# A change to a kernel

A Trainium2 kernel in raw Bass. Each change is traced through the code before it is run; then its result is given, and at the end why.

## The inputs

From the reference program:

~~~python
kernel_name = 'mk_recurrent_d4_jaxref_r8_c3e849'
~~~

The reference program's inputs, by name, type and shape:

~~~text
L0_attn_hidden_states: float32 [16, 256, 128]
L0_attn_alpha: float32 [1, 1, 128]
L0_attn_fc_w: float32 [128, 128]
L0_attn_fc_b: float32 [128]
L0_attn_fc_r_w: float32 [128, 128]
L0_attn_fc_r_b: float32 [128]
L0_attn_fc_i_w: float32 [128, 128]
L0_attn_fc_i_b: float32 [128]
L0_attn_fc_gate_w: float32 [128, 128]
L0_attn_fc_gate_b: float32 [128]
L0_attn_norm_w: float32 [128]
L0_attn_norm2_w: float32 [128]
L0_attn_mlp_gate_w: float32 [384, 128]
L0_attn_mlp_gate_b: float32 [384]
L0_attn_mlp_fc_w: float32 [384, 128]
L0_attn_mlp_fc_b: float32 [384]
L0_attn_out_w: float32 [128, 384]
L0_attn_out_b: float32 [128]
L0_ffn_wqkv: float32 [2, 128, 1536]
L0_ffn_q_scale: float32 [2, 64]
L0_ffn_k_scale: float32 [2, 64]
L0_ffn_wo: float32 [2, 512, 128]
L0_ffn_ln_g: float32 [2, 128]
L0_ffn_ln_b: float32 [2, 128]
L0_ffn_w1: float32 [2, 128, 682]
L0_ffn_b1: float32 [2, 682]
L0_ffn_w2: float32 [2, 341, 128]
L0_ffn_b2: float32 [2, 128]
L1_attn_w_attn: float32 [384, 128]
L1_attn_w_proj: float32 [128, 128]
L1_ffn_Wg: float32 [128, 8]
L1_ffn_bg: float32 [8]
L1_ffn_W1: float32 [8, 128, 512]
L1_ffn_b1: float32 [8, 512]
L1_ffn_W2: float32 [8, 512, 128]
L1_ffn_b2: float32 [8, 128]
L2_attn_Wqa: float32 [128, 64]
L2_attn_Wqb: float32 [64, 128]
L2_attn_Wkva: float32 [128, 32]
L2_attn_Wkvb: float32 [32, 64]
L2_attn_Wout: float32 [128, 128]
L2_attn_bout: float32 [128]
L2_ffn_W1: float32 [512, 128]
L2_ffn_b1: float32 [512]
L2_ffn_W2: float32 [128, 512]
L2_ffn_b2: float32 [128]
L3_attn_W_kv: float32 [128, 32]
L3_attn_g_kv: float32 [32]
L3_attn_W_kdec: float32 [32, 128]
L3_attn_W_vdec: float32 [32, 128]
L3_attn_W_q: float32 [128, 64]
L3_attn_W_qdec: float32 [64, 128]
L3_attn_W_krope: float32 [128, 512]
L3_attn_W_qrope: float32 [64, 512]
L3_attn_W_o: float32 [128, 128]
L3_ffn_w_freq_real: float32 [128, 128]
L3_ffn_w_freq_imag: float32 [128, 128]
L3_ffn_bias: float32 [128]
~~~

## The kernel

This version passes the check below. Parts that the changes do not touch are left out, as marked.

~~~python
from contextlib import ExitStack
import numpy as np
import concourse.bass as bass
from concourse import mybir
ALU = mybir.AluOpType
ACT = mybir.ActivationFunctionType
AX = mybir.AxisListType
F32 = mybir.dt.float32
BF16 = mybir.dt.bfloat16
I32, U32 = mybir.dt.int32, mybir.dt.uint32
P = 128
B, L = 16, 256
# ... lines 13 to 16 left out
H16, D8 = 16, 8
GW = 64
KEY_LAG, VALUE_LAG = 4, 6
# ... lines 20 to 25 left out
NEXP, EH = 8, 512
BIG = -1e30
CREDIT = 3
def const_cast():
# ... lines 30 to 40 left out
    parts = [("ident", ident), ("causal_q", causal), ("causal_k", causal.T), ("local_q0", local_q0),
# ... lines 42 to 49 left out
def const_local_rope():
    half = np.arange(0, D64, 2, dtype=np.float32)
# ... lines 52 to 60 left out
def const_rope8():
# ... lines 62 to 64 left out
    cos, sin = np.cos(fr)[:, d // 2].T, np.sin(fr)[:, d // 2].T
    return [("cos", cos), ("sin", np.where(d % 2 == 0, -1.0, 1.0)[:, None] * sin)]
def const_rope32():
    inv = np.float32(1.0) / np.float32(10000.0) ** (np.arange(0, 32, 2, dtype=np.float32) / np.float32(32))
    fr = np.outer(np.arange(L, dtype=np.float32), inv).astype(np.float32).astype(np.float64)
    cos, sin = [], []
# ... lines 71 to 91 left out
def widths(parts):
    at, where = 0, {}
# ... lines 94 to 97 left out
CAST = widths([(n, a.shape[1]) for n, a in const_cast()])
# ... lines 99 to 115 left out
def pack(tile, where):
    def part(name, lo=0, n=None, rows=P):
        at, width = where[name]
# ... lines 119 to 123 left out
def at_least(eng, sem, value):
    if isinstance(value, int) and value <= 0:
        return
    eng.wait_ge(sem, value)
# ... lines 128 to 134 left out
def layer_norm(k, call, src, dst, shift=False, affine=None, gate=None):
# ... lines 136 to 138 left out
    with ExitStack() as ctx:
# ... lines 140 to 144 left out
        if shift or gate is not None:
            @block.gpsimd
            def _(pool):
# ... lines 148 to 151 left out
                for t in range(NT):
                    if shift:
                        pool.wait_ge(s.ln_free, base + t + 1)
                        nc.gpsimd.tensor_copy(hs[0:64, t % U, :], src[0:64, cols(t)]).then_inc(s.ln_copied, 1)
# ... lines 156 to 177 left out
        def _(act):
            if gate is not None:
                for t in range(NT):
                    nc.scalar.activation(k.Y[:, cols(t)], k.Y[:, cols(t)], ACT.Silu).then_inc(s.silu, 1)
# ... lines 182 to 225 left out
def rms_norm(k, call, src, dst, weight, rows=P, mean="mean", before=None):
# ... lines 227 to 229 left out
    with ExitStack() as ctx:
# ... lines 231 to 264 left out
        def _(dve):
            nc.vector.tensor_scalar(wh[0:rows, :], weight, -0.5, None, ALU.mult).then_inc(s.rms_weight, 1)
            dve.wait_ge(s.rms_weight, call + 1)
# ... lines 268 to 360 left out
def recurrent_mixer(k, w, work):
    nc, s = k.nc, k.s
    XN, S, Y = k.XN, k.S, k.Y
# ... lines 364 to 367 left out
    sp = outer.enter_context(nc.sbuf_tensor("mix_sp", [P, 6], F32))
# ... lines 369 to 409 left out
    with outer as ctx:
# ... lines 411 to 433 left out
        def _(pool):
            for c in range(NC):
                cols = slice(c * 2 * TILE, (c + 1) * 2 * TILE)
                pool.wait_ge(s.decay, c + 1)
                nc.gpsimd.tensor_tensor(a2[:, c, :], R[:, cols], R[:, cols], ALU.mult).then_inc(s.decay2, 1)
            for t in range(NT):
                cols = slice(t * TILE, (t + 1) * TILE)
                pool.wait_ge(s.gated, t + 1)
                nc.gpsimd.tensor_tensor(Uv[:, cols], Uv[:, cols], XN[:, cols], ALU.add).then_inc(s.hs2, 1)
        @block.vector
        def _(dve):
            for c in range(NC):
                cols = slice(c * 2 * TILE, (c + 1) * 2 * TILE)
# ... lines 447 to 454 left out
            for t in range(NT):
                cols = slice(t * TILE, (t + 1) * TILE)
# ... lines 457 to 473 left out
def done(i, lag):
    return min(max(i - lag + 1, 0), B) if isinstance(i, int) else i - lag + 1
def live(i, lag):
    return not isinstance(i, int) or 0 <= i - lag < B
# ... lines 478 to 480 left out
LA_VALUE_LAG, LA_RING = 1, 2
LA_SCALED_FIRST = 2
LA_MAX_AT = 6
POOL_SCALED = [(1, 0, 0), (1, 1, 1), (1, 2, 0), (1, 3, 1), (0, 0, 0), (0, 1, 1)]
def local_attention(k, layer, w, rope, X0, Yd):
    nc, s, ps = k.nc, k.s, k.ps
    row0 = layer * B
    W65 = D64 + 1
    NS = 3
    NPOOL = len(POOL_SCALED)
    with ExitStack() as ctx:
        sb = lambda n, shape, dt=F32: ctx.enter_context(nc.sbuf_tensor(f"la{layer}_{n}", shape, dt))
# ... lines 493 to 501 left out
        ta = sb("ta", [P, 2, 2 * L])
        tb = sb("tb", [P, 2, 2 * L])
# ... lines 504 to 513 left out
        def scaled(n, g, j, e):
            part, chunk = placed(j, e)
            src = slice(32 * j, 32 * j + 32)
            to = QK[part:part + 32, n, g, :, :].rearrange("p (c a) t -> p c a t", a=2)[:, :, chunk, :]
            return to, rn[src, 2 * g:2 * g + 2, :], tc[src, g, :, e, :]
        @block.gpsimd
        def _(pool):
# ... lines 521 to 525 left out
            def step(i, n):
                b = row0 + i
                for x in range(H8):
                    if live(i, 0) and x == 0:
                        at_least(pool, s.la_vprod, 2 * (b - NS + 1) if live(i, NS) else 0)
                        nc.gpsimd.tensor_copy(hs[0:64, n, :], X0[0:64, bass.ds(i * L, L)]).then_inc(s.la_shifted, 1)
                        pool.wait_ge(s.la_shifted, 2 * b + 1)
                        nc.gpsimd.tensor_copy(hs[64:128, n, 1:L], X0[64:128, bass.ds(i * L, L - 1)]
# ... lines 534 to 542 left out
                    if live(i, 1) and x in (2, 3):
# ... lines 544 to 549 left out
                        for m in range(first, first + NPOOL // 2):
                            to, norm, src = scaled((n - 1) % NS, *POOL_SCALED[m])
                            nc.gpsimd.tensor_tensor(to, norm, src, ALU.mult).then_inc(s.la_qkp, 1)
                            pool.wait_ge(s.la_qkp, NPOOL * (b - 1) + m + 1)
                    if live(i, 0) and x in LA_PRODUCTS:
# ... lines 555 to 558 left out
                        nc.gpsimd.tensor_tensor(tc[:, p // 2, p % 2, :, :].rearrange("p e t -> p (e t)"), ta[:, p % 2, :],
                                                tb[:, p % 2, :], ALU.add).then_inc(s.la_rotated, 1)
            rows_pipeline(pool, step, 4, NS)
        @block.tensor
        def _(pe):
# ... lines 564 to 581 left out
            def head(n, h):
                part, chunk = placed(h % 4, 0)
                at = h // 4 * 2 + chunk
                return QK[part:part + 64, n, 0, at, :], QK[part:part + 64, n, 1, at, :]
# ... lines 586 to 631 left out
            def turn(i, half):
                b = row0 + i - 4
                pe.wait_ge(s.la_divided, 4 * b + 2 * (half + 1))
                bank6_read(i)
                at_least(pe, s.la_turned, 2 * b + half)
                pe.nop(nofuse=True)
                for c in range(2):
                    for q in range(2):
                        at = c * L + q * P
                        m = nc.tensor.transpose(ps[:, 6, at:at + P], ot[:, q, 2 * half + c, :], k.cf("identf"))
# ... lines 642 to 654 left out
            def step(i, n):
                for x in range(H8):
                    if live(i, 0) and x in LA_PRODUCTS:
                        product(i, n, LA_PRODUCTS[x])
                    row = 1 if x >= LA_MAX_AT else 2
                    if live(i, row):
                        maxima(i - row, (n - row) % NS, (x - LA_MAX_AT) % H8)
# ... lines 662 to 665 left out
                    row = 3 if x >= LA_VALUE_LAG else 4
                    if live(i, row):
                        values(i - row, (n - row) % NS, (x - LA_VALUE_LAG) % H8)
# ... lines 669 to 680 left out
        def _(act):
            act.wait_ge(s.la_init, 3 * (layer + 1))
            def step(i, n):
                b = row0 + i
                for x in range(H8):
# ... lines 686 to 696 left out
                    if live(i, 2) and x == 6:
# ... lines 698 to 700 left out
                        nc.scalar.copy(mT[:, (n - 2) % NS, :], ps[:, 6, 0:L]).then_inc(s.la_mt, 1)
# ... lines 702 to 708 left out
                    if live(i, 1) and x in (1, 2):
# ... lines 710 to 712 left out
                        nc.scalar.copy(V[:, (n - 1) % NS, x - 1, :, 0:D64], ps[:, 1 + x, :].rearrange("p (h d) -> p h d", d=D64)
                                       ).then_inc(s.la_vread, 1)
                    if live(i, 4) and x in (2, 3):
# ... lines 716 to 718 left out
                        nc.scalar.copy(oT[:, c:c + 2, :].rearrange("p c t -> p (c t)"), ps[:, 6, :]
# ... lines 720 to 722 left out
        def _(dve):
            for g, (c, si, one, two) in enumerate((("qc", "qs", "q1", "q2"), ("kc", "ks", "k1", "k2"))):
                nc.vector.tensor_scalar(tab[:, g, 0, :], rope(c), w(one), None, ALU.mult)
                nc.vector.tensor_scalar(tab[:, g, 1, :], rope(c), w(two), None, ALU.mult)
                nc.vector.tensor_scalar(tab[:, g, 2, :], rope(si), w(two), -1.0, ALU.mult, ALU.mult)
# ... lines 728 to 731 left out
            def rotate(i, p):
# ... lines 733 to 736 left out
                nc.vector.tensor_tensor(ta[:, p % 2, :], ps[:, p % 2, :], flat(tab[:, g, 0:2, :]), ALU.mult)
                nc.vector.tensor_tensor(tb[:, p % 2, 0:L], ps[:, p % 2, L:2 * L], tab[:, g, 2, :], ALU.mult)
                nc.vector.tensor_tensor(tb[:, p % 2, L:2 * L], ps[:, p % 2, 0:L], tab[:, g, 3, :], ALU.mult
# ... lines 740 to 751 left out
            def step(i, n):
                b = row0 + i
                for x in range(H8):
# ... lines 755 to 763 left out
                    if live(i, 4) and x == 5:
                        dve.wait_ge(s.la_out, b - 3)
                        nc.vector.tensor_tensor(Yd[:, bass.ds((i - 4) * L, L)], ps[:, 6, 0:L], X0[:, bass.ds((i - 4) * L, L)],
                                                ALU.add).then_inc(s.la_stored, 1)
                    row = 1 if x >= LA_MAX_AT else 2
                    h = (x - LA_MAX_AT) % H8
                    if live(i, row):
                        r = b - row
# ... lines 772 to 792 left out
                    if live(i, 1) and x in (2, 3):
                        half = own[:LA_SCALED_FIRST] if x == 2 else own[LA_SCALED_FIRST:]
# ... lines 795 to 799 left out
                        for g, j, e in half:
                            to, norm, src = scaled((n - 1) % NS, g, j, e)
                            m = nc.vector.tensor_tensor(to, norm, src, ALU.mult)
# ... lines 803 to 805 left out
def attention(k, call, slots, stack_dt, scale, rounds, value_from, value_w, out_w, out_b, make):
    nc, s, ps = k.nc, k.s, k.ps
    row0 = call * B
    rd0 = k.rounds
    sd0 = k.stack_dmas
    with ExitStack() as ctx:
        sb = lambda n, shape, dt=F32: ctx.enter_context(nc.sbuf_tensor(f"at{call}_{n}", shape, dt))
        a = Core()
        a.value_from = value_from
        a.row0, a.rd0, a.slots = row0, rd0, slots
        a.value_row = 1 if slots > 2 else 2
        xv = sb("xv", [a.value_from[0], slots, L])
        a.Qs = sb("qs", [P, slots, H16 * L], stack_dt)
        a.Ks = sb("ks", [P, slots, H16 * L], stack_dt)
        V = sb("v", [P, slots, 2, 2, 8 * GW + GW])
        nm = sb("nm", [P, 2, H16])
        nb = sb("nb", [P, 2, H16], BF16)
# ... lines 823 to 825 left out
        raw = sb("raw", [P, 2 * L])
        sums = sb("sums", [P, L])
        oT = sb("oT", [P, L])
        def heads(n, q, parity, half):
            lo = 4 * GW * parity + GW // 2 * half
# ... lines 831 to 833 left out
        hq = H16 // quarters
        nst = len(a.stack_loads(0, 0)) * quarters
        k.rounds += rounds * B
        k.stack_dmas += nst * B
# ... lines 838 to 843 stand in the diff
                def load(g):
                    r, nr = i - a.load_row, (n - a.load_row) % slots
                    b = row0 + r
                    if not live(i, a.load_row):
                        return
                    if g == 0:
                        sp.wait_ge(s.at_scratch, 32 * (b + 1))
                        sp.nop(nofuse=True)
                    at_least(sp, s.at_stacked, 16 * (sd0 + nst * r + nst // quarters * g))
                    sp.nop(nofuse=True)
                    if live(i, a.load_row + slots):
                        at_least(sp, s.at_keyed, H16 * (b - slots) + hq * (g + 1))
                        sp.nop(nofuse=True)
                    for dst, src in a.stack_loads(nr, g):
                        sp.dma_start(dst, src).then_inc(s.at_stacked, 16)
                for g in range(quarters // 2):
                    load(g)
                if live(i, 0):
# ... lines 862 to 866 left out
                    for dst, src in a.scratch_stores(n):
                        sp.dma_start(dst, src).then_inc(s.at_scratch, 16)
                for g in range(quarters // 2, quarters):
                    load(g)
# ... lines 871 to 876 stand in the diff
            for n in range(slots):
                for q in range(2):
                    for parity in range(2):
                        m = nc.gpsimd.memset(heads(n, q, parity, 1 - parity), 1.0)
            m.then_inc(s.at_init, 1)
            def step(i, n):
                b = row0 + i
                for x in range(H16):
                    if live(i, 0):
                        a.pool_round(pool, i, n, x)
                    if live(i, 4) and x == VALUE_LAG + 4:
                        pool.wait_ge(s.at_rec, b - 3)
                        at_least(pool, s.at_out, b - 4)
                        for g in range(4):
                            r = slice(32 * g, 32 * g + 32)
                            nc.gpsimd.tensor_tensor(oT[r, :], raw[r, g % 2 * L:(g % 2 + 1) * L], sums[r, :], ALU.mult
                                                    ).then_inc(s.at_divided, 1)
                            pool.wait_ge(s.at_divided, 4 * (b - 4) + g + 1)
                r = i + 1 - a.value_row
                if live(i, a.value_row - 1):
                    if live(i, a.value_row - 1 + slots):
                        at_least(pool, s.at_vprod, row0 + r - slots + 1)
                    nc.gpsimd.tensor_copy(xv[:, (n + 1 - a.value_row) % slots, :],
                                          value_from[1][0:value_from[0], bass.ds(r * L, L)]).then_inc(s.at_fetched, 1)
# ... lines 901 to 909 stand in the diff
                at_least(pe, s.at_vread, row0 + done(i - 1, a.value_row))
                at_least(pe, s.at_stored, row0 + done(i - 1, 4))
                pe.nop(nofuse=True)
                for q in range(2):
                    m = nc.tensor.transpose(ps[:, 1, q * P:(q + 1) * P], m2[:, q, :], k.cf("identf"))
                m.then_inc(s.at_shift, 1)
            def value_rows(i, n):
                pe.wait_ge(s.at_fetched, row0 + done(i, a.value_row))
# ... lines 918 to 923 left out
            def output(i):
                pe.wait_ge(s.at_divided, 4 * (row0 + i - 3))
                at_least(pe, s.at_vread, row0 + done(i, a.value_row))
# ... lines 927 to 929 left out
            def maxima(i, n, h):
                u = H16 * (row0 + i) + h
# ... lines 932 to 934 left out
                q, kk = a.Qs[:, n, h * L:(h + 1) * L], a.Ks[:, n, h * L:(h + 1) * L]
# ... lines 936 to 941 left out
            def keyed(i, n, h):
                u = H16 * (row0 + i) + h
# ... lines 944 to 946 left out
                q, kk = a.Qs[:, n, h * L:(h + 1) * L], a.Ks[:, n, h * L:(h + 1) * L]
# ... lines 948 to 950 left out
                nc.tensor.matmul(o[:, 0:128], k.cb("ident"), k.cb("causal_k"), start=False, stop=False)
                nc.tensor.matmul(o[:, 0:256], sel, mT[:, n, 0:256], start=False, stop=True)
                nc.tensor.matmul(o[:, 256:384], kk[:, 128:256], q[:, 128:256], start=True, stop=False)
                nc.tensor.matmul(o[:, 256:384], k.cb("ident"), k.cb("causal_k"), start=False, stop=False)
# ... lines 955 to 962 stand in the diff
                o = ps[row:row + GW, 7, g % 2 * L:(g % 2 + 1) * L]
                w = pr[:, h % RING, :]
                nc.tensor.matmul(o, V[:, n, 0, g // 2, lo:lo + GW], w[:, 0:L], start=(j == 0), stop=False)
                nc.tensor.matmul(o[:, P:L], V[:, n, 1, g // 2, lo:lo + GW], w[:, L:L + P], start=False, stop=(j == 3)
                                 ).then_inc(s.at_attended, 1)
            def step(i, n):
                for x in range(H16):
                    if live(i, 0) and x % ROUND == 0 and x // ROUND < rounds:
# ... lines 971 to 975 left out
                    for stage, lag in ((keyed, KEY_LAG), (values, VALUE_LAG)):
                        row = 3 + (x < lag)
                        if live(i, row):
                            stage(i - row, (n - row) % slots, (x - lag) % H16)
                    if live(i, a.value_row) and x == 7:
                        value_rows(i, (n - a.value_row) % slots)
                    if live(i, 4) and x == 14:
                        output(i)
# ... lines 984 to 997 stand in the diff
                        u = H16 * (b - row) + h
                        act.wait_ge(s.at_keyed, u + 1)
                        at_least(act, s.at_attended, u - RING + 1)
                        nc.scalar.activation(pr[:, h % RING, :], ps[:, 4 + h % 2, 0:384], ACT.Exp, scale=scale
                                             ).then_inc(s.at_prob, 1)
                    if live(i, 0):
                        a.act_round(act, i, n, x)
                    if live(i, 3) and x == 1:
                        act.wait_ge(s.at_shift, b - 2)
                        if live(i, 3 + slots):
# ... lines 1008 to 1019 stand in the diff
                        for q in range(2):
                            made = ps[:, 1, q * P:(q + 1) * P].rearrange("p (g r j d) -> p g r j d", r=2, j=4, d=D8)
                            for parity in range(2):
                                m = nc.scalar.copy(heads((n - a.value_row) % slots, q, parity, parity), made[:, :, parity])
                        m.then_inc(s.at_vread, 1)
# ... lines 1025 to 1034 stand in the diff
                    if live(i, 2):
                        dve.wait_ge(s.at_score, H16 * (b - 2) + x + 1)
                        if x == 0:
                            at_least(dve, s.at_m2, 3 * (b - 2))
                        nc.vector.tensor_reduce(nm[:, 0, x:x + 1], ps[:, 2 + x % 2, 0:128], AX.X, ALU.max, negate=True)
# ... lines 1040 to 1043 left out
                    if live(i, 4) and x == VALUE_LAG + 3:
                        dve.wait_ge(s.at_sums, b - 3)
                        nc.vector.reciprocal(sums[:], sums[:]).then_inc(s.at_rec, 1)
                    if live(i, 4) and x == 15:
                        dve.wait_ge(s.at_out, b - 3)
                        to = k.S[:, bass.ds((i - 4) * L, L)]
                        if out_b is None:
                            m = nc.vector.tensor_copy(to, ps[:, 1, 0:L])
# ... lines 1052 to 1057 stand in the diff
                    nc.vector.tensor_copy(nb[:], nm[:]).then_inc(s.at_m2, 1)
                    dve.wait_ge(s.at_m2, c + 1)
                    at_least(dve, s.at_shift, b - 2)
                    nc.vector.tensor_copy(m2[:, :, 0:H16], nb[:]).then_inc(s.at_m2, 1)
                    nc.vector.tensor_tensor(m2[:, :, 32:48], nm[:], nb[:], ALU.subtract).then_inc(s.at_m2, 1)
            rows_pipeline(dve, step, 4, slots)
def nothing(*_):
    pass
def split_stacks(k, a, sb, name):
    nc, s = k.nc, k.s
    a.parts = sb("parts", [P, 3, 2 * L], BF16)
# ... lines 1069 to 1071 left out
    def scratch_stores(n):
        return [(scr[n, j].rearrange("s p t -> p s t"), a.parts[:, :, j * L:(j + 1) * L]) for j in range(2)]
    def stack_loads(n, g):
        q, kk = (scr[n, j].rearrange("s (d h) t -> (s d) (h t)", h=H16) for j in range(2))
        return ([(a.Qs[0:24, n, :], q[0:24]), (a.Qs[24:40, n, :], q[0:16]), (a.Qs[40:48, n, :], q[0:8])]
                + [(a.Ks[8 * j:8 * j + 8, n, :], kk[0:8]) for j in range(3)]
                + [(a.Ks[24 + 8 * j:32 + 8 * j, n, :], kk[8:16]) for j in range(2)]
                + [(a.Ks[40:48, n, :], kk[16:24])])
    a.scratch_stores, a.stack_loads = scratch_stores, stack_loads
    a.wait_parts = lambda sp, i: sp.wait_ge(s.at_parts, a.row0 + i + 1)
    def leading(act, i, src):
        at_least(act, s.at_scratch, 32 * (a.row0 + i))
        nc.scalar.copy(a.parts[:, 0, :], src).then_inc(s.at_hi, 1)
    def rest(dve, i, src):
        dve.wait_ge(s.at_hi, a.row0 + i + 1)
        at_least(dve, s.at_parts, a.row0 + i)
        return nc.vector.tensor_tensor(a.res[:], src, a.parts[:, 0, :], ALU.subtract)
    def middle(act, i):
        act.wait_ge(s.at_res, a.row0 + i + 1)
        nc.scalar.copy(a.parts[:, 1, :], a.res[:]).then_inc(s.at_mid, 1)
    def last(pool, i):
        pool.wait_ge(s.at_mid, a.row0 + i + 1)
        nc.gpsimd.tensor_tensor(a.parts[:, 2, :], a.res[:], a.parts[:, 1, :], ALU.subtract).then_inc(s.at_parts, 1)
    a.leading, a.rest, a.middle, a.last = leading, rest, middle, last
def alibi_attention(k, w, alibi):
    nc, s, ps = k.nc, k.s, k.ps
# ... lines 1098 to 1123 stand in the diff
        a.product = product
        def act_round(act, i, n, x):
            if x == 2:
                act.wait_ge(s.at_product, a.rd0 + i + 1)
# ... lines 1128 to 1131 left out
        def vector_round(dve, i, n, x):
            if x == 3:
                a.rest(dve, i, ps[:, 0, :]).then_inc(s.at_res, 1)
                dve.wait_ge(s.at_res, a.row0 + i + 1)
                nc.vector.sem_inc(s.at_used, 1)
        a.vector_round = vector_round
    attention(k, 0, 3, BF16, float(1 / np.sqrt(8.0)), 1, (P, k.XN), w("wv"), w("wo"), None, make)
def rope8_attention(k, w, fold):
    nc, s, ps = k.nc, k.s, k.ps
# ... lines 1141 to 1158 stand in the diff
        def pool_round(pool, i, n, x):
            if x in (2, ROUND + 2):
                r = x // ROUND
                pool.wait_ge(s.at_used, a.rd0 + 2 * i + r + 1)
                at_least(pool, s.at_res, a.row0 + i)
                nc.gpsimd.tensor_tensor(tq[:, r, :], ta[:, r, :], tb[:, r, :], ALU.add).then_inc(s.at_sum, 1)
# ... lines 1165 to 1174 left out
    attention(k, 1, 3, BF16, float(D8 ** -0.5), 2, (P, k.XN), fold[:, 4, :], w("wo"), w("bo"), make)
def latent_attention(k, w, fold, kvn):
    nc, s, ps = k.nc, k.s, k.ps
    def make(a, sb):
        ta, tb = sb("ta", [P, 2, 2 * L]), sb("tb", [P, 2, 2 * L])
        qk = sb("parts", [P, 2, 5, L])
        scr = nc.dram_tensor("scratch_latent", (a.slots, 2, 5 * P, L), F32)
        a.load_groups, a.load_row = 4, 1
        def scratch_stores(n):
            return [(scr[n, j].rearrange("(c p) t -> p c t", p=P), qk[:, j, :, :]) for j in range(2)]
        def stack_loads(n, g):
            cols = slice(g * H16 // a.load_groups * L, (g + 1) * H16 // a.load_groups * L)
# ... lines 1187 to 1193 stand in the diff
            sp.wait_ge(s.at_sum, 2 * B + 4 * (i + 1))
        a.wait_parts = wait_parts
        def product(i, n, r):
            x = k.XN[:, bass.ds(i * L, L)]
            if r == 0:
                nc.tensor.matmul(ps[:, 0, 0:L], fold[:, 0:P], x, start=True, stop=True)
# ... lines 1200 to 1207 stand in the diff
                act.wait_ge(s.at_product, a.rd0 + 5 * i + 1)
                at_least(act, s.at_scratch, 32 * (a.row0 + i))
                nc.scalar.copy(qk[:, :, 0, :], ps[:, 0, :].rearrange("p (a t) -> p a t", a=2)).then_inc(s.at_content, 1)
                act.wait_ge(s.at_content, i + 1)
                nc.scalar.sem_inc(s.at_used, 1)
        a.act_round = act_round
        def vector_round(dve, i, n, x):
            p = x // ROUND
# ... lines 1216 to 1225 stand in the diff
        def pool_round(pool, i, n, x):
            p = x // ROUND
            if x % ROUND == 2 and 1 <= p < 5:
                c, e = (p - 1) % 2, p % 2
                pool.wait_ge(s.at_used, a.rd0 + 5 * i + p + 1)
                if p == 1:
                    at_least(pool, s.at_scratch, 32 * (a.row0 + i))
                nc.gpsimd.tensor_tensor(qk[:, (p - 1) // 2, 1 + c:4 + c:2, :], ta[:, e, :].rearrange("p (a t) -> p a t", a=2),
                                        tb[:, e, :].rearrange("p (a t) -> p a t", a=2), ALU.add).then_inc(s.at_sum, 1)
        a.pool_round = pool_round
    attention(k, 2, 2, F32, float(40.0 ** -0.5), 5, (32, kvn), w("vd", rows=32), w("wo"), None, make)
def experts(k, w, both):
    nc, s, ps = k.nc, k.s, k.ps
    NCH = N // P
    XT = NCH + NEXP - 1
    XN = k.XN
    tokens = k.Y
# ... lines 1243 to 1245 left out
    with ExitStack() as ctx:
        sb = lambda n, shape, dt=F32: ctx.enter_context(nc.sbuf_tensor(f"moe_{n}", shape, dt))
# ... lines 1248 to 1255 left out
        at = sb("at", [P, NCH, NEXP])
# ... lines 1257 to 1277 left out
        with nc.Block() as block:
# ... lines 1279 to 1285 left out
            def _(pool):
# ... lines 1287 to 1297 left out
                for c in range(NCH):
                    nc.gpsimd.indirect_dma_start(sorted_in, bass.IndirectOffsetOnAxis(place_i[:, c:c + 1], 0),
# ... lines 1300 to 1302 left out
            def _(pe):
                for t in range(NT):
                    nc.tensor.matmul(ps[0:NEXP, t, :], w("wg"), XN[:, t * TILE:(t + 1) * TILE], start=True, stop=True
# ... lines 1306 to 1311 left out
                for t in range(NT):
                    if t == 7:
                        pe.wait_ge(s.moe_tokens, 1)
                    for q in range(4):
                        at_ = t * TILE + q * P
                        m = nc.tensor.transpose(ps[:, 1 + t % 7, q * P:(q + 1) * P], XN[:, at_:at_ + P], k.cf("identf"))
# ... lines 1318 to 1322 left out
                nc.tensor.matmul(ps[:, 0, n:2 * n], k.cf("before"), flat, start=True, stop=True
                                 ).then_inc(s.moe_prefix, 1)
            @block.scalar
            def _(act):
# ... lines 1327 to 1330 left out
                for t in range(NT):
                    act.wait_ge(s.moe_back, t + 1)
                    nc.scalar.copy(tokens[:, t * TILE:(t + 1) * TILE], ps[:, 1 + t % 7, :]).then_inc(s.moe_tokens, 1)
            @block.vector
            def _(dve):
# ... lines 1336 to 1344 left out
                nc.vector.tensor_tensor(at[:], gs[:], best[:].unsqueeze(2).to_broadcast(wide), ALU.is_equal
                                        ).then_inc(s.moe_hot, 1)
                dve.wait_ge(s.moe_hot, 3)
                nc.vector.scalar_tensor_tensor(out=hot[:], in0=at[:], scalar=-16.0, in1=iota, op0=ALU.mult, op1=ALU.add
# ... lines 1349 to 1393 left out
        def has(i, lag):
            return not isinstance(i, int) or 0 <= i - lag < XT
        def chosen(eng, t):
            return eng.value_load(expert_i[0:1, bass.ds(t, 1)], min_val=0, max_val=NEXP - 1)
        with nc.Block() as block:
# ... lines 1399 to 1409 left out
            def _(pool):
                def step(i, n):
                    if has(i, 0):
                        if isinstance(i, int):
                            pool.wait_ge(s.moe_sorted, 16 if i < first else 32)
                        at_least(pool, s.moe_turned, i - 1)
                        nc.gpsimd.tensor_copy(xin[:, n, :], xs[:, bass.ds(i, 1), :].rearrange("p t d -> p (t d)")
                                              ).then_inc(s.moe_fetched, 1)
                    if isinstance(i, int) and i == first - 1:
# ... lines 1419 to 1421 left out
            def _(pe):
                def step(i, n):
                    e1 = chosen(pe, i - 1) if has(i, 1) else None
                    e2 = chosen(pe, i - 3) if has(i, 3) else None
                    if has(i, 1):
# ... lines 1427 to 1429 left out
                        nc.tensor.matmul(ps[:, 2 + m, :], xT[:, m, :], w("w1")[:, bass.ds(e1 * EH, EH)], start=True, stop=True
# ... lines 1431 to 1445 left out
                    if has(i, 3):
# ... lines 1447 to 1450 left out
                        for c in range(EH // P):
                            mm = nc.tensor.matmul(ps[:, 6 + m, 0:P], hT[:, m, c * P:(c + 1) * P],
                                                  w("w2")[:, bass.ds(e2 * EH + c * P, P)], start=(c == 0),
# ... lines 1454 to 1457 left out
            def _(act):
                def step(i, n):
# ... lines 1460 to 1464 left out
                    if has(i, 0):
                        act.wait_ge(s.moe_turned, i + 1)
                        at_least(act, s.moe_hidden, i - 1)
                        nc.scalar.copy(xT[:, n, :], ps[:, n, 0:P]).then_inc(s.moe_features, 1)
                tile_pipeline(act, step)
            @block.vector
            def _(dve):
                def step(i, n):
# ... lines 1473 to 1475 left out
                    if has(i, 1):
# ... lines 1477 to 1479 left out
                        nc.vector.tensor_tensor(hr[:, m, :], ps[:, 2 + m, :], wb("b1")[:, bass.ds(e1 * EH, EH)], ALU.add
                                                ).then_inc(s.moe_biased, 1)
                    if has(i, 3):
                        t = i - 3
                        dve.wait_ge(s.moe_out, t + 1)
                        nc.vector.tensor_tensor(ys[:, bass.ds(t, 1), :].rearrange("p t d -> p (t d)"), ps[:, 6 + m, 0:P],
                                                wb("b2")[:, bass.ds(e2 * P, P)], ALU.add).then_inc(s.moe_stored, 1)
                tile_pipeline(dve, step)
        GR = 8
        with nc.Block() as block:
            @block.gpsimd
            def _(pool):
                for c in range(NCH):
# ... lines 1493 to 1496 left out
                    nc.gpsimd.indirect_dma_start(xs[:, c, :], None, sorted_out,
                                                 bass.IndirectOffsetOnAxis(place_i[:, c:c + 1], 0)).then_inc(gathered, 16)
# ... lines 1499 to 1507 left out
            def _(act):
                for t in range(NT):
                    act.wait_ge(s.moe_back, NT + t + 1)
                    nc.scalar.copy(k.Y[:, t * TILE:(t + 1) * TILE], ps[:, t, :])
def ternary(k, call, wt):
    nc, s, ps = k.nc, k.s, k.ps
    n = 512
    with ExitStack() as ctx:
        part = ctx.enter_context(nc.sbuf_tensor(f"tern_part{call}", [P, 2], F32))
        lim = ctx.enter_context(nc.sbuf_tensor(f"tern_lim{call}", [P, 3], F32))
        lowt = ctx.enter_context(nc.sbuf_tensor(f"tern_low{call}", [P, n], F32))
        hi = ctx.enter_context(nc.sbuf_tensor(f"tern_hi{call}", [P, n], F32))
        block = ctx.enter_context(nc.Block())
        @block.vector
        def _(dve):
            base = 8 * call
# ... lines 1524 to 1527 left out
            dve.wait_ge(s.tern_mean, call + 1)
# ... lines 1529 to 1535 left out
            dve.wait_ge(s.tern_step, 2 * call + 1)
            nc.vector.tensor_tensor(wt, wt, lowt[:], ALU.add).then_inc(s.tern_step, 1)
            nc.vector.sem_inc(s.tern, 1)
        @block.tensor
        def _(pe):
            pe.wait_ge(s.tern, 8 * call + 1)
            nc.tensor.matmul(ps[:, 0, 0:1], k.cf("mean"), part[:, 0:1], start=True, stop=True).then_inc(s.tern_mean, 1)
def fold_products(k, sem, jobs):
    nc, ps = k.nc, k.ps
    done = k.folds
    k.folds += len(jobs)
    with nc.Block() as block:
        @block.tensor
        def _(pe):
            for j, (out, pairs) in enumerate(jobs):
# ... lines 1551 to 1553 left out
                mm.then_inc(k.s.fold, 1)
        @block.vector
        def _(dve):
            for j, (out, pairs) in enumerate(jobs):
                m, n = out.shape[0], out.shape[-1]
                dve.wait_ge(k.s.fold, done + j + 1)
                nc.vector.tensor_copy(out, ps[0:m, j, 0:n]).then_inc(k.s.folded, 1)
def gated_linear(k, call, weight, bias, src, out):
    nc, s, ps = k.nc, k.s, k.ps
    base = call * NT
    cols = lambda t: slice(t * TILE, (t + 1) * TILE)
    with nc.Block() as block:
        @block.tensor
        def _(pe):
            for t in range(NT):
                nc.tensor.matmul(ps[:, t, :], weight, src[:, cols(t)], start=True, stop=True).then_inc(s.lin_product, 1)
        @block.scalar
        def _(act):
            for t in range(NT):
                act.wait_ge(s.lin_product, t + 1)
                nc.scalar.activation(k.Y[:, cols(t)], ps[:, t, :], ACT.Silu, bias=bias).then_inc(s.silu, 1)
        @block.vector
        def _(dve):
            for t in range(NT):
                dve.wait_ge(s.silu, base + t + 1)
                nc.vector.tensor_tensor(k.Y[:, cols(t)], k.S[:, cols(t)], k.Y[:, cols(t)], ALU.mult).then_inc(s.gate_times, 1)
                dve.wait_ge(s.gate_times, base + t + 1)
                nc.vector.tensor_tensor(k.X[:, cols(t)], k.X[:, cols(t)], k.Y[:, cols(t)], ALU.add).then_inc(s.gate_added, 1)
# ... lines 1582 to 1587 left out
class Signals:
    def __init__(self, new):
# ... lines 1590 to 1597 left out
        self.cast = new("cast")
# ... lines 1599 to 1678 left out
        self.at_init = new("at_init")
        self.at_vprod = new("at_vprod")
        self.at_fetched = new("at_fetched")
        self.at_used = new("at_used")
# ... lines 1683 to 1690 left out
        self.at_divided = new("at_divided")
        self.at_attended = new("at_attended")
        self.at_sums = new("at_sums")
        self.at_raw = new("at_raw")
        self.at_zeroed = new("at_zeroed")
# ... lines 1696 to 1702 left out
        self.at_content = new("at_content")
        self.alibi_loaded = new("alibi_loaded")
        self.alibi_cast = new("alibi_cast")
        self.alibi_rows = new("alibi_rows")
# ... lines 1707 to 1736 left out
        self.fold = new("fold")
# ... lines 1738 to 1743 left out
def program(nc, x, cast, conf, rope0, alibi_q, alibi_k, l0a, l0f0, l0f1, l1, moe, moeb, l2, l3, out, stop=99):
    with ExitStack() as ctx:
# ... lines 1746 to 1748 left out
        sb = lambda n, shape, dt=F32: ctx.enter_context(nc.sbuf_tensor(n, shape, dt))
        k.X, k.XN, k.S, k.Y = (sb(n, [P, N]) for n in ("x", "xn", "s", "y"))
        castt = sb("cast", [P, CAST[1]], BF16)
# ... lines 1752 to 1754 left out
        k.ps = ctx.enter_context(nc.psum_tensor("ps", [P, 8, TILE], F32))
        k.shifts = k.rounds = k.stack_dmas = k.folds = 0
        raw = k.Y[:, 0:CAST[1]]
# ... lines 1758 to 1764 left out
        with stack:
            new = lambda n, shape, dt=F32: stack.enter_context(nc.sbuf_tensor(n, shape, dt))
            f0, f1, r0 = new("w_l0f0", [P, W_L0F[1]]), new("w_l0f1", [P, W_L0F[1]]), new("w_l0t", [P, W_L0T[1]])
            with nc.sbuf_tensor("w_l0a", [P, W_L0A[1]], F32) as a0:
                with nc.Block() as block:
                    @block.sync
                    def _(sp):
# ... lines 1772 to 1775 left out
                        sp.dma_start(raw, cast).then_inc(s.load_const, 16)
# ... lines 1777 to 1782 left out
                    def _(dve):
                        nc.vector.memset(k.eps5[:], 1e-5).then_inc(s.credit, 1)
                        nc.vector.memset(k.eps6[:], 1e-6).then_inc(s.credit, 1)
                        nc.vector.sem_inc(s.ln_free, U)
                        nc.vector.sem_inc(s.rms_free, U)
                        nc.vector.sem_inc(s.ff_gelu, CREDIT)
                        nc.vector.sem_inc(s.ff_value_used, CREDIT)
                        nc.vector.sem_inc(s.ff_hid_used, CREDIT)
                        nc.vector.sem_inc(s.ff_out_used, 2)
                        nc.vector.sem_inc(s.mix_used, 2)
                        dve.wait_ge(s.load_const, 32)
                        nc.vector.tensor_copy(castt[:], raw).then_inc(s.cast, 1)
# ... lines 1795 to 1813 left out
            for layer, t in enumerate((f0, f1)):
                w = pack(t, W_L0F[0])
                src = k.XN if layer == 0 else k.Y
# ... lines 1817 to 1846 left out
        with ExitStack() as inner:
            t2 = inner.enter_context(nc.sbuf_tensor("w_l2", [P, W_L2[1]], F32))
            fold = inner.enter_context(nc.sbuf_tensor("l2_fold", [P, 5, P], F32))
# ... lines 1850 to 1869 left out
        with ExitStack() as inner:
            t3 = inner.enter_context(nc.sbuf_tensor("w_l3", [P, W_L3[1]], F32))
            fold = inner.enter_context(nc.sbuf_tensor("l3_fold", [P, 5 * P], F32))
# ... lines 1873 to 1892 left out
def lay(where, **parts):
    packed = np.zeros((P, where[1]), np.float32)
    for name, a in parts.items():
        at, n = where[0][name]
# ... lines 1897 to 1905 left out
def padded(a, sizes):
    out, at = [], 0
# ... lines 1908 to 1911 left out
def kernel(**inputs):
# ... lines 1913 to 1954 left out
    packs["l2"] = lay(W_L2, qaT=a["Wqa"].T, qb=a["Wqb"][:, DH], qbr=a["Wqb"][:, swap], kvaT=a["Wkva"].T, kb=kb[:, DH],
                      kbr=kb[:, swap], vb=vb, wo=a["Wout"], bo=col(a["bout"]),
                      cos=dict(const_rope8())["cos"], sin=dict(const_rope8())["sin"],
# ... lines 1958 to 1970 left out
~~~

## The check

Each version is built for the chip and then run in the instruction-level simulator with its race detector on. The run must end, and the outputs must be finite and agree with the reference within bounds. A version can fail by a data race, a semaphore race, a deadlock, NaN or inf, wrong values, a read of memory that it has not written, or a refusal by the build. The simulator fills memory that was never written with NaN and refuses most reads of bytes that still belong to an earlier tile.

## Change 1, to the kernel above

~~~diff
--- before.py
+++ after.py
@@ -838,6 +838,7 @@
         block = ctx.enter_context(nc.Block())
         @block.sync
         def _(sp):
+            a.load_constant_rows(sp)
             sp.wait_ge(s.at_zeroed, 2 * (call + 1))
             a.fill_constant_rows(sp)
             def step(i, n):
@@ -871,6 +872,7 @@
             rows_pipeline(sp, step, 4, slots)
         @block.gpsimd
         def _(pool):
+            nc.gpsimd.memset(a.Ks[:], 0.0).then_inc(s.at_zeroed, 1)
             nc.gpsimd.memset(V[:], 0.0).then_inc(s.at_init, 1)
             nc.gpsimd.memset(m2[:], 0.0).then_inc(s.at_init, 1)
             pool.wait_ge(s.at_init, 3 * call + 2)
@@ -901,9 +903,9 @@
             rows_pipeline(pool, step, 4, slots)
         @block.tensor
         def _(pe):
-            pe.wait_ge(s.at_init, 3 * (call + 1))
             def product(i, n, r):
-                at_least(pe, s.at_used, rd0 + rounds * i + r)
+                before = r - 2 if r >= 2 else rounds - 1 - (rounds - 1 - r) % 2 - rounds
+                at_least(pe, s.at_used, rd0 + rounds * i + before + 1)
                 a.product(i, n, r).then_inc(s.at_product, 1)
             def shifts(i):
                 pe.wait_ge(s.at_m2, 3 * (row0 + i - 2))
@@ -955,8 +957,9 @@
                 nc.tensor.matmul(o[:, 256:384], sel, mT[:, n, 128:256], start=False, stop=True).then_inc(s.at_keyed, 1)
             def values(i, n, h):
                 pe.wait_ge(s.at_prob, H16 * (row0 + i) + h + 1)
+                if h % 8 == 0:
+                    at_least(pe, s.at_raw, 2 * (row0 + i) - 1 + h // 8)
                 if h == 0:
-                    at_least(pe, s.at_raw, row0 + i)
                     pe.wait_ge(s.at_vread, row0 + i + 1)
                 g, j = h // 4, h % 4
                 lo, row = 4 * GW * (g % 2) + GW * j, GW * (g // 2)
@@ -984,14 +987,16 @@
             rows_pipeline(pe, step, 4, slots)
         @block.scalar
         def _(act):
-            act.wait_ge(s.at_init, 3 * (call + 1))
+            a.act_init(act)
             def step(i, n):
                 b = row0 + i
                 for x in range(H16):
-                    if live(i, 4) and x == VALUE_LAG:
-                        act.wait_ge(s.at_attended, H16 * (b - 3))
-                        at_least(act, s.at_divided, 4 * (b - 4))
-                        nc.scalar.copy(raw[:], ps[:, 7, :]).then_inc(s.at_raw, 1)
+                    for half, at, row in ((0, VALUE_LAG + 8, 3), (1, VALUE_LAG, 4)):
+                        if live(i, row) and x == at:
+                            act.wait_ge(s.at_attended, H16 * (b - row) + 8 * (half + 1))
+                            at_least(act, s.at_divided, 4 * (b - row))
+                            r = slice(64 * half, 64 * half + 64)
+                            nc.scalar.copy(raw[r, :], ps[r, 7, :]).then_inc(s.at_raw, 1)
                     row = 3 + (x < KEY_LAG)
                     if live(i, row):
                         h = (x - KEY_LAG) % H16
@@ -1008,12 +1013,14 @@
                             at_least(act, s.at_keyed, H16 * (b - 2 - slots))
                         nc.scalar.copy(mT[:, (n - 3) % slots, :], ps[:, 1, 0:L]).then_inc(s.at_mt, 1)
                     if live(i, 4) and x == VALUE_LAG + 1:
-                        act.wait_ge(s.at_raw, b - 3)
+                        act.wait_ge(s.at_raw, 2 * (b - 3))
                         for g in range(4):
                             r = g // 2 * GW + GW // 2 * (1 - g % 2)
                             m = nc.scalar.copy(sums[32 * g:32 * g + 32, :], raw[r:r + 32, g % 2 * L:(g % 2 + 1) * L])
                         m.then_inc(s.at_sums, 1)
                     if live(i, a.value_row) and x == 9:
+                        if isinstance(i, int) and i == a.value_row:
+                            act.wait_ge(s.at_init, 3 * (call + 1))
                         act.wait_ge(s.at_vprod, b + 1 - a.value_row)
                         if live(i, a.value_row + slots):
                             at_least(act, s.at_attended, H16 * (b + 1 - a.value_row - slots))
@@ -1025,10 +1032,7 @@
             rows_pipeline(act, step, 4, slots)
         @block.vector
         def _(dve):
-            for st in (a.Qs, a.Ks):
-                nc.vector.memset(st[:], 0.0).then_inc(s.at_zeroed, 1)
-            a.vector_init(dve)
-            dve.wait_ge(s.at_init, 3 * (call + 1))
+            nc.vector.memset(a.Qs[:], 0.0).then_inc(s.at_zeroed, 1)
             def step(i, n):
                 b = row0 + i
                 for x in range(H16):
@@ -1052,6 +1056,8 @@
                         else:
                             m = nc.vector.tensor_scalar(to, ps[:, 1, 0:L], out_b, None, ALU.add)
                         m.then_inc(s.at_stored, 1)
+                if isinstance(i, int) and i == 2:
+                    dve.wait_ge(s.at_init, 3 * (call + 1))
                 if live(i, 2):
                     c = 3 * (b - 2)
                     dve.wait_ge(s.at_max, H16 * (b - 1))
@@ -1098,26 +1104,24 @@
     def make(a, sb):
         split_stacks(k, a, sb, "alibi")
         half = H16 * L // 2
-        rows16 = sb("alibi", [64, half], BF16)
+        rows16 = sb("alibi", [P, half], BF16)
+        parts = [(j, c, slice(32 * j + 64 * c, 32 * j + 64 * c + 6)) for j in range(2) for c in range(2)]
         a.pool_round = lambda pool, i, n, x: a.last(pool, i) if x == 6 else None
+        def load(sp):
+            for j, c, r in parts:
+                sp.dma_start(k.Y[r, 0:half], alibi[j][:, c * half:(c + 1) * half]).then_inc(s.alibi_loaded, 16)
+        a.load_constant_rows = load
         def fill(sp):
-            for j in range(2):
-                sp.dma_start(k.Y[32 * j:32 * j + 6, :], alibi[j]).then_inc(s.alibi_loaded, 16)
-            for c in range(2):
-                sp.wait_ge(s.alibi_cast, 2 * (c + 1))
-                for n in range(a.slots):
-                    for st, r in ((a.Qs, 0), (a.Ks, 32)):
-                        sp.dma_start(st[48:54, n, c * half:(c + 1) * half], rows16[r:r + 6, :]).then_inc(s.alibi_rows, 16)
-                sp.wait_ge(s.alibi_rows, 32 * a.slots * (c + 1))
+            sp.wait_ge(s.alibi_cast, 1)
+            for n in range(a.slots):
+                for j, c, r in parts:
+                    sp.dma_start((a.Qs, a.Ks)[j][48:54, n, c * half:(c + 1) * half], rows16[r, :]).then_inc(s.alibi_rows, 16)
+            sp.wait_ge(s.alibi_rows, 64 * a.slots)
         a.fill_constant_rows = fill
-        def init(dve):
-            dve.wait_ge(s.alibi_loaded, 32)
-            for c in range(2):
-                at_least(dve, s.alibi_rows, 32 * a.slots * c)
-                for j in range(2):
-                    r = slice(32 * j, 32 * j + 6)
-                    nc.vector.tensor_copy(rows16[r, :], k.Y[r, c * half:(c + 1) * half]).then_inc(s.alibi_cast, 1)
-        a.vector_init = init
+        def cast(act):
+            act.wait_ge(s.alibi_loaded, 64)
+            nc.scalar.copy(rows16[:], k.Y[:, 0:half]).then_inc(s.alibi_cast, 1)
+        a.act_init = cast
         def product(i, n, r):
             nc.tensor.matmul(ps[:, 0, 0:L], w("wq"), k.XN[:, bass.ds(i * L, L)], start=True, stop=True)
             return nc.tensor.matmul(ps[:, 0, L:2 * L], w("wk"), k.XN[:, bass.ds(i * L, L)], start=True, stop=True)
@@ -1141,18 +1145,18 @@
     def make(a, sb):
         split_stacks(k, a, sb, "rope8")
         ta, tb, tq = sb("ta", [P, 2, L]), sb("tb", [P, 2, L]), sb("tq", [P, 2, L])
-        a.fill_constant_rows = a.vector_init = nothing
+        a.load_constant_rows = a.fill_constant_rows = a.act_init = nothing
         def product(i, n, r):
-            nc.tensor.matmul(ps[:, 0, 0:L], fold[:, 2 * r, :], k.XN[:, bass.ds(i * L, L)], start=True, stop=True)
-            return nc.tensor.matmul(ps[:, 0, L:2 * L], fold[:, 2 * r + 1, :], k.XN[:, bass.ds(i * L, L)], start=True, stop=True)
+            nc.tensor.matmul(ps[:, 6 * r, 0:L], fold[:, 2 * r, :], k.XN[:, bass.ds(i * L, L)], start=True, stop=True)
+            return nc.tensor.matmul(ps[:, 6 * r, L:2 * L], fold[:, 2 * r + 1, :], k.XN[:, bass.ds(i * L, L)], start=True, stop=True)
         a.product = product
         def vector_round(dve, i, n, x):
             if x in (1, ROUND + 1):
                 r = x // ROUND
                 dve.wait_ge(s.at_product, a.rd0 + 2 * i + r + 1)
                 at_least(dve, s.at_sum, 2 * i + r - 1)
-                nc.vector.tensor_tensor(ta[:, r, :], ps[:, 0, 0:L], w("cos"), ALU.mult)
-                nc.vector.tensor_tensor(tb[:, r, :], ps[:, 0, L:2 * L], w("sin"), ALU.mult).then_inc(s.at_used, 1)
+                nc.vector.tensor_tensor(ta[:, r, :], ps[:, 6 * r, 0:L], w("cos"), ALU.mult)
+                nc.vector.tensor_tensor(tb[:, r, :], ps[:, 6 * r, L:2 * L], w("sin"), ALU.mult).then_inc(s.at_used, 1)
             if x == 9:
                 a.rest(dve, i, tq[:].rearrange("p a t -> p (a t)")).then_inc(s.at_res, 1)
         a.vector_round = vector_round
@@ -1187,7 +1191,7 @@
             return [(st[0:5 * P // H16, n, cols], scr[n, j].rearrange("(d h) t -> d (h t)", h=H16)[:, cols])
                     for j, st in enumerate((a.Qs, a.Ks))]
         a.scratch_stores, a.stack_loads = scratch_stores, stack_loads
-        a.fill_constant_rows = a.vector_init = nothing
+        a.load_constant_rows = a.fill_constant_rows = a.act_init = nothing
         def wait_parts(sp, i):
             sp.wait_ge(s.at_content, i + 1)
             sp.nop(nofuse=True)
@@ -1200,8 +1204,8 @@
                 return nc.tensor.matmul(ps[:, 0, L:2 * L], w("kd", rows=32), kvn[0:32, bass.ds(i * L, L)], start=True, stop=True)
             c = (r - 1) % 2
             src = fold[:, P:5 * P] if r < 3 else w("kr")
-            nc.tensor.matmul(ps[:, 0, 0:L], src[:, c * P:(c + 1) * P], x, start=True, stop=True)
-            return nc.tensor.matmul(ps[:, 0, L:2 * L], src[:, (c + 2) * P:(c + 3) * P], x, start=True, stop=True)
+            nc.tensor.matmul(ps[:, r % 2 * 6, 0:L], src[:, c * P:(c + 1) * P], x, start=True, stop=True)
+            return nc.tensor.matmul(ps[:, r % 2 * 6, L:2 * L], src[:, (c + 2) * P:(c + 3) * P], x, start=True, stop=True)
         a.product = product
         def act_round(act, i, n, x):
             if x == 1:
@@ -1216,10 +1220,12 @@
             if x % ROUND == 1 and 1 <= p < 5:
                 c, e = (p - 1) % 2, p % 2
                 dve.wait_ge(s.at_product, a.rd0 + 5 * i + p + 1)
+                if p == 1:
+                    dve.wait_ge(s.at_content, i + 1)
                 at_least(dve, s.at_sum, 2 * B + 4 * i + p - 2)
-                two = ps[:, 0, :].rearrange("p (a t) -> p a t", a=2)
+                two = ps[:, 6 * e, :].rearrange("p (a t) -> p a t", a=2)
                 sin = w("sin", c * 2 * L, 2 * L)
-                nc.vector.tensor_tensor(ta[:, e, :], ps[:, 0, :], w("cos", c * 2 * L, 2 * L), ALU.mult)
+                nc.vector.tensor_tensor(ta[:, e, :], ps[:, 6 * e, :], w("cos", c * 2 * L, 2 * L), ALU.mult)
                 nc.vector.tensor_tensor(tb[:, e, 0:L], two[:, 1, :], sin[:, 0:L], ALU.mult)
                 nc.vector.tensor_tensor(tb[:, e, L:2 * L], two[:, 0, :], sin[:, L:2 * L], ALU.mult).then_inc(s.at_used, 1)
         a.vector_round = vector_round
~~~

### Trace

1. Hunks in order.
- SP: `a.load_constant_rows(sp)` now precedes the wait on `at_zeroed`.
- Pool: zeroes `a.Ks` and increments `at_zeroed`.
- PE: the start wait on `at_init` goes, and the `at_used` threshold becomes `before + 1`.
- PE `values`: waits on `at_raw` at h = 0 and h = 8, bank 7.
- ACT: `act_init`, the `raw` copy in two halves, the `at_raw` count doubled, and `at_init` moved to i == value_row.
- DVE: zeroes only `Qs`, with `at_init` moved to i == 2.
- Alibi: `rows16` is [128, half], with four loads, one cast on ACT, and 64 per slot on `alibi_rows`.
- Rope8 and latent: odd rounds move to bank 6. Latent adds a DVE wait on `at_content`.

2. Zeroing. DVE and Pool each add one to `at_zeroed`, and SP waits for `2 * (call + 1)`. Call 0 needs 2 and call 1 needs 4, so both memsets are required whichever lands first. All stack loads follow on SP, and PE reaches the stacks through `at_stacked`. Nothing can read or overwrite the stacks before the zeros.

3. Removed `at_init` waits. V is filled by Pool. ACT's first write of V is at i == value_row, x == 9, directly after the new `act.wait_ge(s.at_init, 3 * (call + 1))`. PE reads V only after `at_vread`, so it inherits that order. DVE's first write of `m2` is in the tail of step 2, after its moved wait, and PE's transpose follows `at_m2`. The first pipeline steps must come as Python integers for these waits to be emitted. `rows_pipeline` is left out, but a lag-4 pipeline tested with `isinstance(i, int)` needs such a prologue. This closes on the printed lines apart from that helper.

4. Alibi rows. The four slices start at partitions 0, 64, 32 and 96, six rows each, and 4 × 16 = 64 matches `act.wait_ge(s.alibi_loaded, 64)`. Stores are 3 slots × 4 × 16 = 192 = `64 * a.slots`. Could the whole-partition cast meet unwritten bytes of `k.Y`? `sp.dma_start(raw, cast)` writes columns 0 to CAST[1] on all partitions, with `raw = k.Y[:, 0:CAST[1]]`. Whether CAST[1] reaches 2048 lies in unprinted lines, as do some of the earlier writers of Y, so this stays a residual risk. Only the six loaded rows of each slice reach the stacks. Bytes per partition of `rows16` are unchanged.

5. Halves of bank 7. Take call 0, step i = 5. At x = 6 ACT copies half 1 of row 1 after `at_attended` >= 32. At x = 7 the sums wait for `at_raw` >= 4: rows 0 and 1, two halves each, which matches. Pool divides row 1 at x = 10, giving `at_divided` = 8. At x = 14 ACT copies half 0 of row 2, waiting for attended 16·2 + 8 = 40 and divided 8. `raw` is therefore not overwritten before its reader finishes.

6. PE side of the same. Row 2, h = 0 (step 5, x = 6) needs `at_raw` >= 3, which is half 0 of row 1, copied at step 4, x = 14. h = 8 (x = 14) needs 4, which was copied at step 5, x = 6. Heads 0–7 write partitions 0–63 and heads 8–15 write 64–127. PE and ACT may share bank 7 in time but use different quadrants, and the Trainium skill's PSUM page says different quadrants of one bank do not collide. No cycle appears: head 7 is issued at x = 13, before ACT's wait for it at x = 14. In the last trips half 0 of row 15 falls at i = 18 and half 1 at i = 19, both live.

7. Product thresholds.
- rounds = 1: before = -1, so the wait is rd0 + i, as it was.
- rounds = 2: r = 0 gives 2i - 1 and r = 1 gives 2i, the previous use of the same bank. Only DVE increments `at_used` there.
- rounds = 5: r = 0..4 give 5i, 5i - 1, 5i + 1, 5i + 2, 5i + 3. Banks are 0, 6, 0, 6, 0, and each threshold names the previous user of that bank.
Printed users of other banks are 1, 2/3, 4/5 and 7, so bank 6 shows no other owner.

8. Who increments `at_used` in the latent call? Round 0 is ACT: copy `.then_inc(s.at_content, 1)`, `act.wait_ge(s.at_content, i + 1)`, then `nc.scalar.sem_inc(s.at_used, 1)`. Rounds 1–4 are DVE: `.then_inc(s.at_used, 1)` on the last multiply. Formerly product 1 waited for 5i + 1, so DVE's round 1 could not start until ACT's increment had landed. Product 1 now waits for only 5i - 1, and that order is gone.

9. Does the added `dve.wait_ge(s.at_content, i + 1)` restore it? It is met by the copy's completion, which precedes the `sem_inc` on ACT. From that point ACT (wait, `sem_inc`) and DVE (three multiplies, increment) run on separate engines with nothing between them. For i = 0, rd0 = 48: product 2 on PE waits for `at_used` >= 49. Either ACT's increment or DVE's round-1 increment can bring 48 to 49. Product 3's wait for 50 can likewise be met by DVE's rounds 1 and 2 while ACT's increment is outstanding.

10. Does that harm data? Bank 0 is rewritten by product 2. If DVE's increment releases it, DVE has passed `at_content`, so ACT's read is already over. For product 3, two increments include DVE round 1 in any order. Product 0 of the next row needs 5i + 5, hence all five. Data is thus safe, and what remains is a wait that increments of two unordered engines can satisfy.

11. Other multi-engine counts. `at_zeroed` is waited only at its full total (step 2). `at_raw` is ACT alone and `at_product` PE alone. The `at_used` case is different because the waits are intermediate.

12. Weighing. Zeroing, halves, thresholds and counts hold. The fault found is the unordered pair on `at_used` in the latent call, even though likely timing puts ACT first. With a race detector on, the forecast is a semaphore race. The remaining chance of a pass is that the detector accepts the order through `at_content`, because the data stays safe.

Verdict before the run: it fails with a semaphore race (chance of passing: 36 in 100).

### Result

The version failed with a semaphore race.

~~~text
SemaphoreRace: DVE (I-29434) increments semaphore 192:at_used from 49 to 50 and is not ordered after PE (I-25546)'s wait for it >= 49, which can be met by Activation (I-28566) (incremented it to 49) and also by this update: on hardware the wait may pass after either.
~~~

## Trying a fix

Steps 8 and 9 found it. The message's PE wait for 49 is product 2 of latent row 0 (48 + 1), and DVE's 49 to 50 is round 1. DVE needs an order after ACT's `sem_inc`, not after its copy; waiting on `at_used` itself supplies that and leaves product 1 early.

~~~diff
--- before.py
+++ after.py
@@ -1222,5 +1222,5 @@
                 dve.wait_ge(s.at_product, a.rd0 + 5 * i + p + 1)
                 if p == 1:
-                    dve.wait_ge(s.at_content, i + 1)
+                    dve.wait_ge(s.at_used, a.rd0 + 5 * i + 1)
                 at_least(dve, s.at_sum, 2 * B + 4 * i + p - 2)
                 two = ps[:, 6 * e, :].rearrange("p (a t) -> p a t", a=2)
~~~

DVE's four increments of a row now follow ACT's, the one that completes the count 5i + 1, so each intermediate count has one possible order. The next row's ACT increment follows product 0, which waited for all five. The copy still precedes DVE's round, through ACT's own wait on `at_content`. ACT's round 0 needs nothing from DVE's round 1, so no cycle is expected. The remaining risk is a fault later in the latent call that this race hid. Chance of passing: 88 in 100.

The patched version passed the check.

The run confirms that the version passes once DVE's round 1 waits for ACT's increment; it was not run on a chip. The patch cures the fault: the two engines' increments now have a real order. The order it adds is narrow: DVE's first round waits for ACT's `sem_inc` and not just its copy, while the early product 1 and bank 6 stay.

## Why change 1 failed

For a wait for at least a count, an uncounted increment is safe when it is ordered after the wait or after the increments that the wait counted. Before the change the threshold `rounds * i + r` held product 1, and with it DVE's round 1, behind ACT's increment.

By the code the data were safe, as step 10 found. By the code, therefore, only the checker objects; no run on a chip is shown.

The trace in hindsight. The forecast was right. Steps 8 and 9 decided it, and they hold. Step 10's claim that data stay safe holds on recount, Pool's waits of 5i + p + 1 included. Steps 3 and 4 left doubts on the unprinted `rows_pipeline` and on CAST[1] and the earlier writers of `k.Y`; the patched version keeps those lines, so the simulator settles them for this check, not for a chip. Step 11 rightly sets the intermediate waits on `at_used` apart from `at_zeroed`, which is waited for only at its full total.

To carry over. When a change loosens the thresholds of a semaphore that two engines increment, check for each intermediate wait that every increment it does not count is still ordered after the wait, or after the increments that it counts. A wait on the first engine's data copy does not order its separate `sem_inc`.
